# A change to a kernel

A Trainium2 kernel in raw Bass. Each change is traced through the code before it is run; then its result is given, and at the end why.

## The inputs

From the reference program:

~~~python
kernel_name = 'mk_decoder_preln_d1_seqx_r8_6d1da4'
~~~

The reference program's inputs, by name, type and shape:

~~~text
x: float32 [4, 512, 128]
ctx_1024: float32 [4, 77, 128]
mask_BxS2_ik0: int32 [4, 77]
L0_attn_Wq: float32 [128, 128]
L0_attn_bq: float32 [128]
L0_attn_Wk: float32 [128, 128]
L0_attn_bk: float32 [128]
L0_attn_Wv: float32 [128, 128]
L0_attn_bv: float32 [128]
L0_attn_Wo: float32 [128, 128]
L0_attn_bo: float32 [128]
L0_xattn_Wq: float32 [128, 128]
L0_xattn_bq: float32 [128]
L0_xattn_Wk: float32 [128, 128]
L0_xattn_bk: float32 [128]
L0_xattn_Wv: float32 [128, 128]
L0_xattn_bv: float32 [128]
L0_ffn_gate_weight: float32 [8, 128]
L0_ffn_w_gate: float32 [8, 64, 128]
L0_ffn_w_up: float32 [8, 64, 128]
L0_ffn_w_down: float32 [8, 128, 64]
L0_ffn_ws_gate: float32 [128, 128]
L0_ffn_ws_up: float32 [128, 128]
L0_ffn_ws_down: float32 [128, 128]
~~~

## The kernel

This version passes the check below. Parts that the changes do not touch are left out, as marked.

~~~python
import struct
from contextlib import ExitStack
import concourse.bass as bass
from concourse import mybir
ALU = mybir.AluOpType
ACT = mybir.ActivationFunctionType
AX_X = mybir.AxisListType.X
F32 = mybir.dt.float32
BF16 = mybir.dt.bfloat16
I32 = mybir.dt.int32
U32 = mybir.dt.uint32
P = 128
B = 4
N = 512
NT = N // P
H = 16
DK = P // H
NK = 77
E = 8
FC = 5
NPART = 3
QK = NPART * NPART * DK
ROWX = 96
KM = 96
KS = ROWX + NPART
KMX = ROWX + NPART
KSX = ROWX + 2 * NPART
SCALE = float(DK) ** -0.5
EPS = 1e-5
ROUTE = 2.5
TWO_ONES = struct.unpack("f", struct.pack("I", 0x3F803F80))[0]
START = 1
FAR = -1e30
MAX_TILES = [(qt, g, k) for qt, k in enumerate((4, 2, 1, 1)) for g in range(0, 4, k)]
NM = len(MAX_TILES)
XMAX_TILES = [(qt, h, n) for qt in range(NT) for h, n in ((0, 6), (6, 5), (11, 5))]
PIECES = ([[(g, 0, 0)] for g in range(4)]
          + [[(g, 1, 0), (g, 3, 384)] for g in range(4)]
          + [[(0, 2, 0), (1, 2, 256)], [(2, 2, 0), (3, 2, 256)]])
SETS = [(0, 4), (4, 8), (8, 10)]
GROUPS = [(half, e) for half in range(2) for e in range(2)]
SLOTS = 3 * len(GROUPS)
STEPS = 4
HEAD = SLOTS // 3
X_MAX = {(5, 0): (0, 1), (5, 1): (2, 3), (5, 2): (4, 5), (6, 0): (6, 7), (6, 1): (8, 9), (6, 2): (10, 11)}
X_SCORES = {(7, 2): (0,), (7, 3): (1,), (8, 0): (2, 3), (8, 1): (4, 5), (8, 2): (6, 7), (8, 3): (8, 9),
            (9, 0): (10,), (9, 1): (11,), (9, 2): (12,), (9, 3): (13,), (10, 0): (14,), (10, 1): (15,)}
X_VALUES = {(8, 2): 0, (9, 0): 1, (9, 3): 2, (10, 3): 3}
TPG = len(PIECES)
TILES = TPG * len(GROUPS)
POOL_TILES = (0, 3, 5, 8)
def heads(half, e):
    return slice(8 * half + e, 8 * half + 8, 2)
def head(half, e, g):
    return 8 * half + 2 * g + e
def on_pool(t):
    return t % TPG in POOL_TILES
def set_tiles(s):
    return range(TPG * (s // 3) + SETS[s % 3][0], TPG * (s // 3) + SETS[s % 3][1])
def applied_before(t, pool):
    return sum(on_pool(x) == pool for x in range(t + 1))
def kind_of(t):
    return 0 if t % TPG < 4 else 1 if t % TPG < 8 else 2
def first(b):
    return isinstance(b, int) and b == 0
BANK_USES = (4 + 4 * (NM + 1)) // 2
def front_uses(b):
    return 0 if first(b) else BANK_USES * b - 6
def max_uses(b, grp, last=False):
    if grp == 0:
        return BANK_USES * b + 2
    return BANK_USES * b + 8 + 6 * (grp - 1) + (2 if grp == 3 and not last else 0)
C_USES = 36
CT, KV, AT, OUT_PROJ, XNT, XQ, XMAX, XSCORE = 1, 2, 4, 5, 6, 7, 8, 20
HALF = (0, 3)
BETWEEN = (4, 6, 6, 6, 7)
def pairs_before(b, u):
    return 0 if first(b) else sum(n <= u for n in BETWEEN)
def c_uses(b, u):
    return (0 if first(b) else (C_USES // 2 + FC) * b - FC) + u // 2 + pairs_before(b, u)
def c_written(b, u):
    return (0 if first(b) else (C_USES + 2 * FC) * b - 2 * FC) + u + 2 * pairs_before(b, u) + 1
def between(b, c):
    return 0 if isinstance(b, int) and b == B - 1 else BETWEEN[c]
def e_uses(b, c, k):
    return (C_USES // 2 + FC) * (b + 1) - FC + (between(b, c) + 1 - k) // 2 + c
def e_written(b, c, k):
    return (C_USES + 2 * FC) * (b + 1) - 2 * FC + between(b, c) + 2 * c + k + 1
def s_tiles(i, j):
    tiles = set_tiles(i)
    return tiles[j:j + 1] if i % 3 < 2 else tiles if j == 0 else ()
GROUP_3 = {(5, 3): (0, 1), (6, 0): (2, 3), (6, 1): (4, 5), (6, 2): (6,), (6, 3): (7,),
           (7, 0): (8,), (7, 1): (9,), (7, 2): (10,)}
AHEAD = 4
def maxima(i, j):
    if 5 <= i < 8:
        return GROUP_3.get((i, j), ())
    if i % 3 < 2:
        n = AHEAD + 4 * (i % 3) + j
        return (n,) if n < NM else ()
    return (j,)
def max_group(s, i):
    grp = i // 3 + 1 + (i % 3 == 2)
    return s + grp // 4, grp % 4
def max_stage(i, last):
    return not (last and i >= SLOTS - 4)
def batches(engine, slot):
    def body(b, last=False):
        for i in range(HEAD, SLOTS):
            slot(i, s=b, c=None if first(b) else b - 1, last=last)
        for i in range(HEAD):
            slot(i, s=None if last else b + 1, c=b, e=None if first(b) else b - 1)
    for i in range(HEAD):
        slot(i, s=0)
# ... lines 115 to 122 left out
POOL_N, DVE_N = applied_before(TILES - 1, True), applied_before(TILES - 1, False)
def decoder_layer(nc, x, ctx_in, mask, w, bias_cols, bias_rows, wgu, wd, gate, squares, decay, sel, iota,
# ... lines 125 to 128 left out
    with ctx:
        def sb(name, shape, dt=F32):
            return ctx.enter_context(nc.sbuf_tensor(name, shape, dt))
        def sem(name):
            s = ctx.enter_context(nc.semaphore(name))
            counted.append(s)
            return s
        counted = []
        q_scr = nc.dram_tensor("q_scr", (NPART, P, N), BF16, kind="Internal").ap()
        k_scr = nc.dram_tensor("k_scr", (2 * NPART - 1, P, N), BF16, kind="Internal").ap()
        qx_scr = nc.dram_tensor("qx_scr", (NPART, P, N), BF16, kind="Internal").ap()
        mask_scr = nc.dram_tensor("mask_scr", (NPART, B, P), BF16, kind="Internal").ap()
        mx_scr = nc.dram_tensor("mx_scr", (NPART * 4, N), BF16, kind="Internal").ap()
        mxx_scr = nc.dram_tensor("mxx_scr", (NPART * H, N), BF16, kind="Internal").ap()
        kx_scr = nc.dram_tensor("kx_scr", (2 * NPART - 1, P, NK), BF16, kind="Internal").ap()
        w_sb = sb("w_sb", [P, 7, P])
        WQ, WK, WV, WO, WXQ, WXK, WXV = range(7)
# ... lines 146 to 188 left out
        at = sb("at", [P, NT, P])
# ... lines 190 to 235 left out
        bank = [ctx.enter_context(nc.psum_tensor(f"bank{i}", [P, N], F32)) for i in range(8)]
# ... lines 237 to 276 left out
        c_free = [sem("c_free0"), sem("c_free1")]
# ... lines 278 to 297 left out
            def _(sp):
                for s in counted:
                    sp.sem_inc(s, START)
        N_FIRST, N_W = 4, 8
        block = ctx.enter_context(nc.Block())
        @block.sync
        def _(sp):
# ... lines 305 to 319 left out
            def stack_rows(scr):
                return scr.rearrange("i (d h) t -> (i d) h t", h=H)
            def parts_out(b):
                sp.wait_ge(s_split, START + 6 * b + 6)
                sp.dma_start(q_scr.rearrange("i r t -> r i t"), q_part[:, :, :]).then_inc(scr_out, 16)
                sp.dma_start(k_scr[0:NPART].rearrange("i r t -> r i t"), k_part[:, :, :]).then_inc(scr_out, 16)
                sp.dma_start(k_scr[NPART:].rearrange("i r t -> r i t"), k_part[:, 0:NPART - 1, :])\
                  .then_inc(scr_out, 16)
# ... lines 328 to 337 left out
            def s_max_rows(b, grp, last):
                sp.wait_ge(mb_free[1], START + max_uses(b, grp, last) + NM // 2 + 1)
                sp.dma_start(mx_scr, mxT[:, :]).then_inc(max_row, 16)
                sp.wait_ge(max_row, START + 128 * b + 32 * grp + 16)
                sp.dma_start(Qs[ROWX:ROWX + NPART, heads(*GROUPS[grp]), :],
                             mx_scr.rearrange("(i h) t -> i h t", h=4)).then_inc(max_row, 16)
            def load_ctx(b):
                if not first(b):
                    sp.wait_ge(c_ready, START + c_written(b - 1, XMAX))
                sp.dma_start(cin[:, :], ctx_in[b]).then_inc(ctx_in_s, 16)
            def mask_row(b):
                sp.wait_ge(xpv_done, START + 4 * b)
                for i in reversed(range(NPART)):
                    sp.dma_start(Kx[ROWX + i:ROWX + i + 1, :, :],
                                 mask_scr[i:i + 1, bass.ds(b, 1), :].broadcast_to([1, H, P]))\
                      .then_inc(mask_rows, 16)
# ... lines 354 to 363 left out
            def x_queries(b):
                sp.wait_ge(x_split, START + 6 * b + 6)
                sp.dma_start(qx_scr.rearrange("i r t -> r i t"), qx_part[:, :, :]).then_inc(xscr_out, 16)
                sp.wait_ge(xscr_out, START + 48 * b + 48)
                for s in range(NPART):
                    row = DK * NPART * s
                    sp.dma_start(Qx[row:row + DK * NPART, :, :], stack_rows(qx_scr)).then_inc(xq_in, 16)
            def store_y(b):
                sp.wait_ge(y_ready, START + b + 1)
                sp.dma_start(out_v[b], yo[:, :, :]).then_inc(y_out, 16)
# ... lines 374 to 406 left out
        def _(pool):
            pool.memset(eps_sb[:, :], EPS)
            pool.memset(half_pow[:, :], -0.5).then_inc(preset, 1)
            def zero_rows(stack):
                return pool.memset(stack[0:ROWX, :, :].bitcast(F32), 0.0)
            def s_norm_step(b):
                pool.wait_ge(s_ln, START + 3 * b + 2)
                pool.tensor_tensor(ve[:, :], mv[:, :, 1], eps_sb[:, :], ALU.add).then_inc(s_rstd, 1)
                pool.wait_ge(s_rstd, START + 2 * b + 1)
                pool.tensor_tensor(rstd[:, :], ve[:, :], half_pow[:, :], ALU.pow).then_inc(s_rstd, 1)
            def s_bias(b):
                if not first(b):
                    pool.wait_ge(c_free[OUT_PROJ % 2], START + c_uses(b - 1, OUT_PROJ) + 1)
                pool.wait_ge(x_in, START + 16 * b + 16)
                pool.tensor_tensor(xb[:, :, :], xin[:, :, :], brow[:, 1:2, :].broadcast_to([P, NT, P]),
                                   ALU.add).then_inc(xb_done, 1)
            def s_values_in(b):
                pool.wait_ge(mb_free[1], START + front_uses(b) + 2)
                pool.wait_ge(pv_done, START + 12 * b)
                for e in range(2):
                    for t in range(NT):
                        v = v_sb[:, t].rearrange("p (g e d) -> p g e d", e=2, d=DK)[:, :, e, :]
                        bv = brow[:, 0].rearrange("p (g e d) -> p g e d", e=2, d=DK)[:, :, e, :]
                        last = pool.tensor_tensor(Vs[:, t, e:H:2, DK * e:DK * e + DK], v, bv, ALU.add)
                last.then_inc(v_in, 1)
            def x_norm_step(b, k):
                pool.wait_ge(x_ln, START + 6 * b + 3 * k + 2)
                pool.tensor_tensor(vex[:, :], mvx[:, :, 1], eps_sb[:, :], ALU.add).then_inc(x_rstd, 1)
                pool.wait_ge(x_rstd, START + 4 * b + 2 * k + 1)
                pool.tensor_tensor(rstdx[:, :], vex[:, :], half_pow[:, :], ALU.pow).then_inc(x_rstd, 1)
            def decay_tiles(b, s):
                for t in set_tiles(s):
                    if on_pool(t):
                        pool.wait_ge(exp_done, START + TILES * b + t + 1)
                        pool.tensor_tensor(Ps[:, t % TPG, :], Ps[:, t % TPG, :], dec[:, kind_of(t), :],
                                           ALU.mult).then_inc(dec_pool, 1)
# ... lines 443 to 481 left out
        def _(act):
            def copy(dst, src, signal):
                act.activation(dst, src, ACT.Copy).then_inc(signal, 1)
            def load_x(b):
                act.wait_ge(xb_done, START + b)
                act.wait_ge(s_ln, START + 3 * b)
                act.dma_start(xin[:, :, :], x_v[b]).then_inc(x_in, 16)
            def s_front(b):
                act.wait_ge(s_tr, START + b + 1)
                act.wait_ge(s_proj, START + 3 * b)
                copy(xnT[:, :], mx_bank[0][:, :], mb_free[0])
            def s_queries_keys(b):
                for i, part in ((0, q_part), (1, k_part)):
                    act.wait_ge(s_proj, START + 3 * b + 1 + i)
                    act.wait_ge(scr_out, START + 48 * b)
                    act.wait_ge(s_split, START + 6 * b)
                    ps = mx_bank[1 - i]
                    act.activation(qk_f[:, i, :], ps[:, :], ACT.Identity, bias=bcol[:, i:i + 1])
                    act.activation(part[:, 0, :], ps[:, :], ACT.Identity, bias=bcol[:, i:i + 1])\
                       .then_inc(mb_free[1 - i], 1)
            def s_max_row(b, grp):
                act.wait_ge(mx_tr, START + 4 * b + grp + 1)
                act.wait_ge(max_row, START + 128 * b + 32 * grp)
                copy(mxT[:, :], mx_bank[1][0:NPART * 4, 0:N // 2].bitcast(BF16), mb_free[1])
            def s_exp(b, i, t):
                act.wait_ge(sc_ready, START + TILES * b + t + 1)
                act.wait_ge(pv_done, START + (max(i - 2, 0) if first(b) else SLOTS * b + i - 2))
                act.activation(Ps[:, t % TPG, :], sc_bank[t % 2][:, :], ACT.Exp, scale=SCALE)\
                   .then_inc(exp_done, 1)
            def s_out(b, half):
                act.wait_ge(pv_done, START + SLOTS * b + 6 * half + 6)
                if not first(b):
                    act.wait_ge(c_ready, START + c_written(b - 1, XMAX))
                copy(Nh[:, half, :], s_bank[:, :], sb_free)
            def s_at(b):
                act.wait_ge(c_ready, START + c_written(b, AT))
                copy(atT[:, :], c_bank[AT % 2][:, :], c_free[AT % 2])
            def c_context(b):
                act.wait_ge(c_ready, START + c_written(b, CT))
                copy(cT[:, :], c_bank[CT % 2][:, 0:NK], c_free[CT % 2])
            def c_keys(b):
                act.wait_ge(c_ready, START + c_written(b, KV))
                act.wait_ge(xscr_out, START + 48 * b)
                act.activation(kx_f[:, :], c_bank[KV % 2][:, 0:NK], ACT.Identity, bias=bcol[:, 3:4])
                act.activation(kx_part[:, 0, :], c_bank[KV % 2][:, 0:NK], ACT.Identity, bias=bcol[:, 3:4])\
                   .then_inc(kx_ready, 1)
            def c_norm(b):
                act.wait_ge(c_ready, START + c_written(b, XNT))
                copy(xn2T[:, :], c_bank[XNT % 2][:, :], c_free[XNT % 2])
            def c_queries(b):
                act.wait_ge(c_ready, START + c_written(b, XQ))
                act.activation(qx_f[:, :], c_bank[XQ % 2][:, :], ACT.Identity, bias=bcol[:, 2:3])
                act.activation(qx_part[:, 0, :], c_bank[XQ % 2][:, :], ACT.Identity, bias=bcol[:, 2:3])\
                   .then_inc(c_free[XQ % 2], 1)
            def c_max_row(b):
                act.wait_ge(xb_ready, START + 10 * b + 1)
                act.wait_ge(xmax_row, START + 32 * b)
                copy(mxxT[:, :], x_bank[0:NPART * H, 0:N // 2].bitcast(BF16), xb_free)
                act.wait_ge(xb_free, START + 8 * b + 1)
                act.dma_start(mxx_scr, mxxT[:, :]).then_inc(xmax_row, 16)
            def c_max_stack(b):
                act.wait_ge(xmax_row, START + 32 * b + 16)
                act.dma_start(Qx[ROWX + NPART:ROWX + 2 * NPART, :, :], mxx_scr.rearrange("(i h) t -> i h t", h=H))\
                   .then_inc(xmax_row, 16)
            def c_exp(b, t):
                u = XSCORE + t
                act.wait_ge(c_ready, START + c_written(b, u))
                act.wait_ge(xpv_done, START + 4 * b + max(t // 4 - 1, 0))
                act.activation(Px[:, t % 8, :], c_bank[u % 2][:, :], ACT.Exp, scale=SCALE)\
                   .then_inc(c_free[u % 2], 1)
            def c_out(b, half):
                act.wait_ge(xpv_done, START + 4 * b + 2 * half + 2)
                copy(Nx[:, half, :], x_bank[:, :], xb_free)
            def experts_in(b):
                act.wait_ge(xb_ready, START + 10 * b + 4)
                copy(xeT[:, :], x_bank[:, :], xb_free)
            def logits(b):
                act.wait_ge(xb_ready, START + 10 * b + 5)
                act.activation(eg[:, :, :], x_bank[:, 0:NT * E].rearrange("p (t e) -> p t e", e=E),
                               ACT.Exp, scale=-1.0).then_inc(xb_free, 1)
            def expert(b, c):
                act.wait_ge(c_ready, START + e_written(b, c, 0))
                act.activation(th[:, :], c_bank[0][:, :], ACT.Tanh, scale=0.5).then_inc(tanh_done, 1)
            def weights(b):
                act.wait_ge(xb_ready, START + 10 * b + 6)
                copy(combT[0:NPART * E, :], x_bank[0:NPART * E, 0:N // 2].bitcast(BF16), xb_free)
            def slot(i, s=None, c=None, e=None, last=False):
                for j in range(STEPS):
                    at = (i, j)
                    if s is not None:
                        for t in s_tiles(i, j):
                            s_exp(s, i, t)
                        if i % 3 == 2 and j == 0 and not (last and i == 11):
                            s_max_row(s + (i == 11), (i // 3 + 1) % 4)
                        if at == (6, 2):
                            s_out(s, 0)
                        elif not last:
                            if at == (4, 0):
                                load_x(s + 1)
                            elif at == (5, 0):
                                s_front(s + 1)
                            elif at == (5, 1):
                                s_queries_keys(s + 1)
                    if c is not None:
                        for t in X_SCORES.get(at, ()):
                            c_exp(c, t)
                        if at == (0, 2):
                            s_out(c, 1)
                            c_context(c)
                        elif at == (0, 3):
                            c_keys(c)
# ... lines 593 to 604 left out
                        elif at == (10, 3):
                            c_out(c, 1)
                    if e is not None:
                        if at == (0, 1):
                            experts_in(e)
                        elif at == (0, 3):
                            logits(e)
                        elif at == (1, 0):
                            expert(e, 0)
                        elif at == (2, 0):
                            weights(e)
                            expert(e, 1)
                        elif at == (2, 2):
                            expert(e, 2)
                        elif at == (2, 3):
                            expert(e, 3)
                        elif at == (3, 0):
                            expert(e, 4)
            act.wait_ge(first_in, 16 * N_FIRST)
            s_front(0)
            s_queries_keys(0)
            s_max_row(0, 0)
            act.wait_ge(preset, 6)
            batches(act, slot)
        @block.vector
        def _(dve):
            def carry(i):
                dve.memset(spare[0:1, i:i + 1], 0.0)
            def norm_stats(src, st, m, steps, at):
                for t in range(NT):
                    last = dve.bn_stats(st[:, t, :], src[:, t, :])
                last.then_inc(steps, 1)
                dve.wait_ge(steps, START + at + 1)
                carry(0)
                for t in range(NT):
                    last = dve.bn_aggr(m[:, t, :], st[:, t, :])
                last.then_inc(steps, 1)
            def norm_apply(src, m, r, dst, steps, at, scale_sem, scale_at):
                dve.wait_ge(steps, START + at + 2)
                dve.wait_ge(scale_sem, START + scale_at)
                for t in range(NT):
                    last = dve.tensor_scalar(dst[:, t, :], src[:, t, :], m[:, t, 0:1], r[:, t:t + 1],
                                             ALU.subtract, ALU.mult)
                last.then_inc(steps, 1)
            def s_stats(b):
                dve.wait_ge(x_in, START + 16 * b + 16)
                norm_stats(xin, stats, mv, s_ln, 3 * b)
            def s_apply(b):
                dve.wait_ge(s_tr, START + b)
                norm_apply(xin, mv, rstd, xn, s_ln, 3 * b, s_rstd, 2 * b + 2)
            def s_front(b):
                n = front_uses(b)
                dve.wait_ge(scr_out, START + 48 * b)
                for i, part in ((0, q_part), (1, k_part)):
                    dve.wait_ge(mb_free[1 - i], START + n + 1 + i)
                    dve.tensor_tensor(qk_r[:, i, :], qk_f[:, i, :], part[:, 0, :], ALU.subtract)\
                       .then_inc(s_split, 1)
                for i, part in ((0, q_part), (1, k_part)):
                    dve.wait_ge(s_split, START + 6 * b + 1 + i)
                    dve.tensor_copy(part[:, 1, :], qk_r[:, i, :]).then_inc(s_split, 1)
                for i, part in ((0, q_part), (1, k_part)):
                    dve.wait_ge(s_split, START + 6 * b + 3 + i)
                    dve.tensor_tensor(part[:, 2, :], qk_r[:, i, :], part[:, 1, :], ALU.subtract)\
                       .then_inc(s_split, 1)
            def s_value_rows(b):
                dve.wait_ge(s_proj, START + 3 * b + 3)
                dve.wait_ge(v_in, START + b)
                dve.tensor_copy(v_sb[:, :, :], mx_bank[1][:, :].rearrange("p (t d) -> p t d", d=P))\
                   .then_inc(mb_free[1], 1)
            def s_max(b, grp, n, last):
                base = max_uses(b, grp, last)
                qt, g, k = MAX_TILES[n]
                dve.wait_ge(max_ready, START + 4 * NM * b + NM * grp + n + 1)
                if n == 0:
                    dve.wait_ge(mx_split, START + 16 * b + 4 * grp)
                w = P * (qt + 1)
                dve.tensor_reduce(mx[:, qt, g:g + k],
                                  mx_bank[n % 2][:, 0:k * w].rearrange("p (h k) -> p h k", k=w),
                                  axis=AX_X, op=ALU.max, negate=True).then_inc(mb_free[n % 2], 1)
                if n == NM - 1:
                    dve.wait_ge(mb_free[0], START + base + (NM + 1) // 2)
                    dve.wait_ge(mb_free[1], START + base + NM // 2)
                    dve.wait_ge(mx_tr, START + 4 * b + grp)
                    split(mx, mx_r, mx_part, mx_split, 16 * b + 4 * grp)
            def split(src, rest, part, steps, at):
                dve.tensor_copy(part[:, :, 0, :], src[:, :, :]).then_inc(steps, 1)
                dve.wait_ge(steps, START + at + 1)
                dve.tensor_tensor(rest[:, :, :], src[:, :, :], part[:, :, 0, :], ALU.subtract).then_inc(steps, 1)
                dve.wait_ge(steps, START + at + 2)
                dve.tensor_copy(part[:, :, 1, :], rest[:, :, :]).then_inc(steps, 1)
                dve.wait_ge(steps, START + at + 3)
                dve.tensor_tensor(part[:, :, 2, :], rest[:, :, :], part[:, :, 1, :], ALU.subtract)\
                   .then_inc(steps, 1)
            def s_decay(b, t):
                if not on_pool(t):
                    dve.wait_ge(exp_done, START + TILES * b + t + 1)
                    dve.tensor_tensor(Ps[:, t % TPG, :], Ps[:, t % TPG, :], dec[:, kind_of(t), :],
                                      ALU.mult).then_inc(dec_dve, 1)
# ... lines 703 to 715 left out
            def s_tail(b, half):
                u = HALF[half]
                if half:
                    dve.wait_ge(c_free[HALF[0] % 2], START + c_uses(b, HALF[0]) + 1)
                normalise(b, half, c_bank[u % 2], den, at, c_ready, c_written(b, u), s_norm, 2 * b + half,
                          c_free[u % 2])
            def s_result(b):
                dve.wait_ge(c_ready, START + c_written(b, OUT_PROJ))
                dve.wait_ge(xb_done, START + b + 1)
                dve.wait_ge(x_norm, START + 3 * b)
                dve.tensor_tensor(x1[:, :, :], c_bank[OUT_PROJ % 2][:, :].rearrange("p (t d) -> p t d", d=P),
                                  xb[:, :, :], ALU.add).then_inc(c_free[OUT_PROJ % 2], 1)
            def c_keys(b):
                dve.wait_ge(kx_ready, START + b + 1)
                dve.wait_ge(xpv_done, START + 4 * b)
                for e in range(2):
                    src = c_bank[KV % 2][0:NK, P:2 * P].rearrange("p (g e d) -> p g e d", e=2, d=DK)[:, :, e, :]
                    bv = brow[0:NK, 2, :].rearrange("p (g e d) -> p g e d", e=2, d=DK)[:, :, e, :]
                    last = dve.tensor_tensor(Vx[0:NK, e:H:2, DK * e:DK * e + DK], src, bv, ALU.add)
                last.then_inc(c_free[KV % 2], 1)
                dve.tensor_tensor(kx_r[:, :], kx_f[:, :], kx_part[:, 0, :], ALU.subtract).then_inc(x_split, 1)
                dve.wait_ge(x_split, START + 6 * b + 1)
                dve.tensor_copy(kx_part[:, 1, :], kx_r[:, :]).then_inc(x_split, 1)
                dve.wait_ge(x_split, START + 6 * b + 2)
                dve.tensor_tensor(kx_part[:, 2, :], kx_r[:, :], kx_part[:, 1, :], ALU.subtract)\
                   .then_inc(x_split, 1)
            def c_stats(b):
                dve.wait_ge(c_free[OUT_PROJ % 2], START + c_uses(b, OUT_PROJ) + 1)
                norm_stats(x1, statsx, mvx, x_ln, 6 * b)
            def c_apply(b):
                norm_apply(x1, mvx, rstdx, xn2, x_ln, 6 * b, x_rstd, 4 * b + 2)
            def c_front(b):
                dve.wait_ge(c_free[XQ % 2], START + c_uses(b, XQ) + 1)
                dve.tensor_tensor(qx_r[:, :], qx_f[:, :], qx_part[:, 0, :], ALU.subtract).then_inc(x_split, 1)
                dve.wait_ge(x_split, START + 6 * b + 4)
                dve.tensor_copy(qx_part[:, 1, :], qx_r[:, :]).then_inc(x_split, 1)
                dve.wait_ge(x_split, START + 6 * b + 5)
                dve.tensor_tensor(qx_part[:, 2, :], qx_r[:, :], qx_part[:, 1, :], ALU.subtract)\
                   .then_inc(x_split, 1)
            def c_max(b, n):
                qt, h, k = XMAX_TILES[n]
                u = XMAX + n
                dve.wait_ge(c_ready, START + c_written(b, u))
                dve.tensor_reduce(mxx[:, qt, h:h + k],
                                  c_bank[u % 2][:, 0:k * NK].rearrange("p (h k) -> p h k", k=NK),
                                  axis=AX_X, op=ALU.max, negate=True).then_inc(c_free[u % 2], 1)
            def c_max_split(b):
                for k in range(2):
                    dve.wait_ge(c_free[k], START + c_uses(b, XSCORE))
                split(mxx, mxx_r, mxx_part, xmx_split, 4 * b)
            def c_tail(b, half):
                if half:
                    dve.wait_ge(xb_free, START + 8 * b + 4)
                normalise(b, half, x_bank, denx, atx, xb_ready, 10 * b + 2 + half, x_norm,
                          3 * b + half, xb_free)
            def c_result(b):
                dve.wait_ge(xb_free, START + 8 * b + 5)
                dve.wait_ge(y_ready, START + b)
                dve.tensor_tensor(x2[:, :, :], x1[:, :, :], atx[:, :, :], ALU.add).then_inc(x_norm, 1)
                dve.wait_ge(x_norm, START + 3 * b + 3)
                norm_stats(x2, statsx, mvx, x_ln, 6 * b + 3)
# ... lines 777 to 793 left out
            def routing_weights(b):
                at = 12 * b
                dve.wait_ge(g_step, START + at + 4)
                dve.tensor_copy(topf[:, :, :], topi[:, :, 0:2])
                dve.reciprocal(wsum[:, :, :], wsum[:, :, :]).then_inc(g_step, 1)
                dve.wait_ge(g_step, START + at + 5)
                dve.scalar_tensor_tensor(topw[:, :, :], top[:, :, 0:2], ROUTE, wsum[:, :, :].broadcast_to([P, NT, 2]),
                                         ALU.mult, ALU.mult).then_inc(g_step, 1)
                dve.wait_ge(g_step, START + at + 6)
                for k in range(2):
                    for t in range(NT):
                        last = dve.tensor_scalar(comb[:, k, t, :], iota_sb[:, :], topf[:, t, k:k + 1],
                                                 topw[:, t, k:k + 1], ALU.is_equal, ALU.mult)
                last.then_inc(g_step, 1)
                dve.wait_ge(g_step, START + at + 7)
                dve.tensor_tensor(comb_f[:, :, :], comb[:, 0], comb[:, 1], ALU.add).then_inc(g_step, 1)
            def routing_split(b):
                at = 12 * b
                dve.wait_ge(g_step, START + at + 8)
                split(comb_f, comb_r, comb_part, g_step, at + 8)
            def expert(b, c):
                dve.wait_ge(tanh_done, START + FC * b + c + 1)
                dve.scalar_tensor_tensor(ga[:, :], th[:, :], 1.0, c_bank[0][:, :],
                                         ALU.add, ALU.mult).then_inc(c_free[0], 1)
                dve.wait_ge(c_ready, START + e_written(b, c, 1))
                dve.wait_ge(c_free[0], START + e_uses(b, c, 0) + 1)
                dve.scalar_tensor_tensor(hm[:, c, :], ga[:, :], 0.5, c_bank[1][:, :],
                                         ALU.mult, ALU.mult).then_inc(c_free[1], 1)
            def expert_weight(b, c):
                if c < FC - 1:
                    dve.wait_ge(xb_ready, START + 10 * b + 7 + c)
                    dve.wait_ge(c_free[1], START + e_uses(b, c, 1) + 1)
                    dve.tensor_tensor(hm[:, c, :], hm[:, c, :], x_bank[:, :], ALU.mult)\
                       .then_inc(gate_done, 1)
            def result(b):
                dve.wait_ge(down_done, START + b + 1)
                dve.wait_ge(y_out, START + 16 * b)
                dve.tensor_tensor(yo[:, :, :], x_bank[:, :].rearrange("p (t d) -> p t d", d=P), x2[:, :, :],
                                  ALU.add).then_inc(y_ready, 1)
            def slot(i, s=None, c=None, e=None, last=False):
                for j in range(STEPS):
                    at = (i, j)
                    if s is not None:
                        if at == (5, 2) and not last:
                            s_value_rows(s + 1)
                        if max_stage(i, last):
                            for n in maxima(i, j):
                                s_max(*max_group(s, i), n, last)
                        if at == (5, 3) and not last:
                            s_front(s + 1)
                        if j:
                            for t in s_tiles(i, j - 1):
                                s_decay(s, t)
                        if j == STEPS - 1:
                            for t in s_tiles(i, j):
                                s_decay(s, t)
                        if not last:
                            if at == (4, 2):
                                s_stats(s + 1)
                            elif at == (4, 3):
                                s_apply(s + 1)
                    if c is not None:
                        for n in X_MAX.get(at, ()):
                            c_max(c, n)
                        if at == (0, 1):
                            s_tail(c, 0)
                        elif at == (0, 3):
                            c_keys(c)
                            s_tail(c, 1)
                        elif at == (2, 0):
                            s_result(c)
                            c_stats(c)
                        elif at == (2, 3):
                            c_apply(c)
                        elif at == (3, 3):
                            c_front(c)
                        elif at == (6, 2):
                            c_max_split(c)
                        elif at == (11, 0):
# ... lines 873 to 878 left out
                    if e is not None:
                        if at == (1, 0):
                            routing(e)
                        elif at == (1, 1):
                            expert(e, 0)
                        elif at == (1, 2):
                            routing_weights(e)
                        elif at == (1, 3):
                            routing_split(e)
                        elif at == (2, 1):
                            expert(e, 1)
                            expert_weight(e, 0)
                        elif at == (2, 2):
                            expert_weight(e, 1)
                        elif at == (2, 3):
                            expert(e, 2)
                            expert_weight(e, 2)
                        elif at == (3, 0):
                            expert(e, 3)
                            expert_weight(e, 3)
                        elif at == (3, 1):
                            expert(e, 4)
                        elif at == (3, 3):
                            result(e)
            dve.memset(Ks[0:ROWX, :, :].bitcast(F32), 0.0).then_inc(set_up, 1)
            s_stats(0)
            s_apply(0)
            dve.wait_ge(first_in, 16 * N_FIRST)
            dve.tensor_copy(id_b[:, :], id_f)
            dve.tensor_copy(diag_b[:, :], diag_f).then_inc(set_up, 1)
# ... lines 909 to 914 left out
            dve.wait_ge(preset, 4)
            for n in range(NM):
                s_max(0, 0, n, False)
            for n in range(AHEAD):
                s_max(0, 1, n, False)
            dve.wait_ge(mask_in, 16)
# ... lines 921 to 938 left out
        def _(pe):
            def mm(dst, lhsT, rhs, start=True, stop=True):
                return pe.matmul(dst, lhsT, rhs, start=start, stop=stop, skip_group_check=True)
            def s_front(b):
                n = front_uses(b)
                pe.wait_ge(s_ln, START + 3 * b + 3)
                pe.wait_ge(mb_free[0], START + n)
                for t in range(NT):
                    last = pe.transpose(mx_bank[0][:, P * t:P * t + P], xn[:, t, :], id_f)
                last.then_inc(s_tr, 1)
            def s_project(b):
                n = front_uses(b)
                pe.wait_ge(mb_free[0], START + n + 1)
                pe.wait_ge(mb_free[1], START + n)
                mm(mx_bank[1][:, :], w_sb[:, WQ, :], xnT[:, :]).then_inc(s_proj, 1)
                mm(mx_bank[0][:, :], w_sb[:, WK, :], xnT[:, :]).then_inc(s_proj, 1)
                pe.wait_ge(mb_free[1], START + n + 1)
                for t in range(NT):
                    last = mm(mx_bank[1][:, P * t:P * t + P], xnT[:, P * t:P * t + P], w_sb[:, WV, :])
                last.then_inc(s_proj, 1)
            def s_max(b, grp, n, last):
                half, e = GROUPS[grp]
                qt, g0, k = MAX_TILES[n]
                w = P * (qt + 1)
                if n == 0:
                    pe.wait_ge(stack_in[half], START + 96 * b + 96)
                pe.wait_ge(mb_free[n % 2], START + max_uses(b, grp, last) + n // 2)
                for i in range(k):
                    h = head(half, e, g0 + i)
                    mm(mx_bank[n % 2][:, w * i:w * i + w], Qs[0:KM, h, P * qt:P * qt + P],
                       Ks[0:KM, h, 0:w], stop=False)
                    ins = mm(mx_bank[n % 2][:, w * i + w - P:w * i + w], id_b[:, :], diag_b[:, :],
                             start=False)
                ins.then_inc(max_ready, 1)
            def s_max_turn(b, grp, last):
                pe.wait_ge(mx_split, START + 16 * b + 4 * grp + 4)
                pe.wait_ge(mb_free[1], START + max_uses(b, grp, last) + NM // 2)
                for t in range(NT):
                    ins = pe.transpose(mx_bank[1][:, P // 2 * t:P // 2 * (t + 1)].bitcast(BF16),
                                       mx_part[:, t].rearrange("p i h -> p (i h)"), id_b[:, :])
                ins.then_inc(mx_tr, 1)
            def s_scores(b, t):
# ... lines 981 to 983 left out
                if t >= 2:
                    pe.wait_ge(exp_done, START + TILES * b + t - 1)
                else:
                    pe.wait_ge(exp_done, START + TILES * b)
                for g, kt, c in PIECES[t % TPG]:
# ... lines 989 to 993 left out
            def s_values(b, s):
# ... lines 995 to 1002 left out
                for i, g, kt, c in sorted(pieces, key=lambda p: (p[2], p[1])):
                    h = head(half, e, g)
                    w = N - P * kt
                    last = mm(s_bank[32 * g:32 * g + 32, P * kt:N], Vs[:, kt, h, :], Ps[:, i, c:c + w],
                              start=(e == 0 and kt == 0), stop=(e == 1 and kt == 2))
                last.then_inc(pv_done, 1)
            def c_use(b, u):
                pe.wait_ge(c_free[u % 2], START + c_uses(b, u))
                return c_bank[u % 2]
            def s_tail(b, half):
                pe.wait_ge(sb_free, START + 2 * b + 1 + half)
                ps = c_use(b, HALF[half])
                for t in range(NT):
                    last = pe.transpose(ps[:, P * t:P * t + P], Nh[:, half, P * t:P * t + P], id_f)
                last.then_inc(c_ready, 1)
            def s_at(b):
                pe.wait_ge(c_free[HALF[1] % 2], START + c_uses(b, HALF[1]) + 1)
                ps = c_use(b, AT)
                for t in range(NT):
                    last = pe.transpose(ps[:, P * t:P * t + P], at[:, t, :], id_f)
                last.then_inc(c_ready, 1)
            def s_out_proj(b):
                pe.wait_ge(c_free[AT % 2], START + c_uses(b, AT) + 1)
                ps = c_use(b, OUT_PROJ)
                for t in range(NT):
                    last = mm(ps[:, P * t:P * t + P], atT[:, P * t:P * t + P], w_sb[:, WO, :])
                last.then_inc(c_ready, 1)
            def c_context(b):
                ps = c_use(b, CT)
                pe.wait_ge(ctx_in_s, START + 16 * b + 16)
                pe.transpose(ps[:, 0:NK], cin[:, :], sq_f[0:NK, 0, 0:NK]).then_inc(c_ready, 1)
            def c_keys(b):
                pe.wait_ge(c_free[CT % 2], START + c_uses(b, CT) + 1)
                ps = c_use(b, KV)
                mm(ps[:, 0:NK], w_sb[:, WXK, :], cT[:, :])
                mm(ps[0:NK, P:2 * P], cT[:, :], w_sb[:, WXV, :]).then_inc(c_ready, 1)
            def c_norm(b):
                pe.wait_ge(x_ln, START + 6 * b + 3)
                ps = c_use(b, XNT)
                for t in range(NT):
                    last = pe.transpose(ps[:, P * t:P * t + P], xn2[:, t, :], id_f)
                last.then_inc(c_ready, 1)
            def c_queries(b):
                pe.wait_ge(c_free[XNT % 2], START + c_uses(b, XNT) + 1)
                ps = c_use(b, XQ)
                mm(ps[:, :], w_sb[:, WXQ, :], xn2T[:, :]).then_inc(c_ready, 1)
# ... lines 1049 to 1059 left out
            def c_max_turn(b):
                pe.wait_ge(xmx_split, START + 4 * b + 4)
                pe.wait_ge(y_ready, START + b)
                for t in range(NT):
                    last = pe.transpose(x_bank[:, P // 2 * t:P // 2 * (t + 1)].bitcast(BF16),
                                        mxx_part[:, t].rearrange("p i h -> p (i h)"), id_b[:, :])
                last.then_inc(xb_ready, 1)
            def c_score(b, t):
                if t == 0:
                    pe.wait_ge(xmax_row, START + 32 * b + 32)
                h = head(t // 8, t // 4 % 2, t % 4)
                ps = c_use(b, XSCORE + t)
                mm(ps[:, :], Kx[0:KSX, h, :], Qx[0:KSX, h, :]).then_inc(c_ready, 1)
            def c_values(b, v):
                for k in range(2):
                    pe.wait_ge(c_free[k], START + c_uses(b, XSCORE + 4 * v) + 2)
                if v % 2 == 0:
                    pe.wait_ge(xb_free, START + 8 * b + 1 + v // 2)
                for g in range(4):
                    last = mm(x_bank[32 * g:32 * g + 32, :], Vx[:, head(v // 2, v % 2, g), :],
                              Px[:, 4 * (v % 2) + g, :], start=v % 2 == 0, stop=v % 2 == 1)
                last.then_inc(xpv_done, 1)
            def c_tail(b, half):
                pe.wait_ge(xb_free, START + 8 * b + 3 + half)
                for t in range(NT):
                    last = pe.transpose(x_bank[:, P * t:P * t + P], Nx[:, half, P * t:P * t + P], id_f)
                last.then_inc(xb_ready, 1)
            def experts_in(b):
                pe.wait_ge(x_ln, START + 6 * b + 6)
                pe.wait_ge(xb_free, START + 8 * b + 5)
                for t in range(NT):
                    last = pe.transpose(x_bank[:, P * t:P * t + P], xe[:, t, :], id_f)
                last.then_inc(xb_ready, 1)
            def logits(b):
                pe.wait_ge(xb_free, START + 8 * b + 6)
                for t in range(NT):
                    last = mm(x_bank[:, E * t:E * t + E], xeT[:, P * t:P * t + P], gate_sb[:, :])
                last.then_inc(xb_ready, 1)
            def expert(b, c):
                for k, w in enumerate((wgu_sb[:, 0], wgu_sb[:, 1])):
                    pe.wait_ge(c_free[k], START + e_uses(b, c, k))
                    mm(c_bank[k][:, :], w[:, P * c:P * c + P], xeT[:, :]).then_inc(c_ready, 1)
            def weights(b):
                pe.wait_ge(g_step, START + 12 * b + 12)
                pe.wait_ge(xb_free, START + 8 * b + 7)
                for t in range(NT):
                    last = pe.transpose(x_bank[:, P // 2 * t:P // 2 * (t + 1)].bitcast(BF16),
                                        comb_part[:, t].rearrange("p i e -> p (i e)"), id_b[:, :])
                last.then_inc(xb_ready, 1)
            def expert_weight(b, c):
                if c:
                    pe.wait_ge(gate_done, START + 4 * b + c)
                else:
                    pe.wait_ge(xb_free, START + 8 * b + 8)
                mm(x_bank[:, :], sel_b[:, c, :], combT[:, :]).then_inc(xb_ready, 1)
            def experts_out(b):
                pe.wait_ge(gate_done, START + 4 * b + 4)
                pe.wait_ge(c_free[1], START + e_uses(b, FC - 1, 1) + 1)
                for t in range(NT):
                    for c in range(FC):
                        last = mm(x_bank[:, P * t:P * t + P], hm[:, c, P * t:P * t + P], wd_sb[:, c, :],
                                  start=c == 0, stop=c == FC - 1)
                last.then_inc(down_done, 1)
            def slot(i, s=None, c=None, e=None, last=False):
                for j in range(STEPS):
                    at = (i, j)
                    if s is not None:
                        for t in s_tiles(i, j):
                            s_scores(s, t)
                        if i and j == 1:
                            s_values(s, i - 1)
                        if at == (10, 3) and not last:
                            s_max_turn(s + 1, 0, last)
                        elif at in ((2, 0), (5, 0), (8, 0)):
                            s_max_turn(s, i // 3 + 1, last)
                        if not last:
                            if at == (5, 0):
                                s_front(s + 1)
                            elif at == (5, 1):
                                s_project(s + 1)
                        if max_stage(i, last):
                            for n in maxima(i, j):
                                s_max(*max_group(s, i), n, last)
                    if c is not None:
                        for n in X_MAX.get(at, ()):
                            c_max(c, n)
                        if at in X_VALUES:
                            c_values(c, X_VALUES[at])
# ... lines 1148 to 1151 left out
                        elif at == (0, 1):
                            s_values(c, SLOTS - 1)
                            c_context(c)
                        elif at == (0, 2):
                            c_keys(c)
                        elif at == (0, 3):
                            s_tail(c, 1)
                        elif at == (1, 1):
                            s_at(c)
                        elif at == (1, 3):
                            s_out_proj(c)
                        elif at == (3, 0):
                            c_norm(c)
                        elif at == (3, 2):
                            c_queries(c)
                        elif at == (6, 3):
                            c_max_turn(c)
                        elif at == (11, 0):
                            c_tail(c, 0)
                        elif at == (11, 1):
                            c_tail(c, 1)
                    if e is not None:
                        if at == (0, 0):
                            experts_in(e)
                        elif at == (0, 2):
                            logits(e)
                        elif at == (1, 0):
                            expert(e, 0)
                        elif at == (2, 0):
                            weights(e)
                            expert(e, 1)
                        elif at == (2, 1):
                            expert_weight(e, 0)
                        elif at == (2, 2):
                            expert_weight(e, 1)
                            expert(e, 2)
                        elif at == (2, 3):
                            expert_weight(e, 2)
                            expert(e, 3)
                        elif at == (3, 0):
                            expert_weight(e, 3)
                            expert(e, 4)
                        elif at == (3, 2):
                            experts_out(e)
            pe.wait_ge(first_in, 16 * N_FIRST)
            s_front(0)
            s_project(0)
            pe.wait_ge(set_up, 2)
            for n in range(NM):
                s_max(0, 0, n, False)
            s_max_turn(0, 0, False)
            for n in range(AHEAD):
                s_max(0, 1, n, False)
            pe.wait_ge(w_in, 16 * N_W)
# ... lines 1206 to 1208 left out
def kernel(**inputs):
# ... lines 1210 to 1219 left out
    def by_dim(w):
        return w.reshape(*w.shape[:-1], H, DK).swapaxes(-1, -2).reshape(w.shape)
    arrays = {
        "x": a["x"], "ctx_in": a["ctx_1024"], "mask": a["mask_BxS2_ik0"],
# ... lines 1224 to 1235 left out
        "iota": np.tile(np.arange(E, dtype=np.float32), (P, 1)),
# ... lines 1237 to 1239 left out
    args = {k: nc.dram_tensor(k, v.shape, mybir.dt.from_np(v.dtype), kind="ExternalInput").ap()
            for k, v in arrays.items()}
    out = nc.dram_tensor("out", (B, N, P), F32, kind="ExternalOutput").ap()
    decoder_layer(nc, out=out, **args)
    return run(nc, [arrays], core_ids=[0]).results[0]["out"]
~~~

## The check

Each version is built for the chip and then run in the instruction-level simulator with its race detector on. The run must end, and the outputs must be finite and agree with the reference within bounds. A version can fail by a data race, a semaphore race, a deadlock, NaN or inf, wrong values, a read of memory that it has not written, or a refusal by the build. The simulator fills memory that was never written with NaN and refuses most reads of bytes that still belong to an earlier tile.

## Change 1, to the kernel above

~~~diff
--- before.py
+++ after.py
@@ -89,15 +89,14 @@
 def s_tiles(i, j):
     tiles = set_tiles(i)
     return tiles[j:j + 1] if i % 3 < 2 else tiles if j == 0 else ()
-GROUP_3 = {(5, 3): (0, 1), (6, 0): (2, 3), (6, 1): (4, 5), (6, 2): (6,), (6, 3): (7,),
-           (7, 0): (8,), (7, 1): (9,), (7, 2): (10,)}
+GROUP_3 = {(6, 0): (0, 1), (6, 1): (2, 3), (6, 2): (4, 5), (6, 3): (6, 7), (7, 0): (8,), (7, 1): (9,), (7, 2): (10,)}
 AHEAD = 4
 def maxima(i, j):
     if 5 <= i < 8:
         return GROUP_3.get((i, j), ())
     if i % 3 < 2:
-        n = AHEAD + 4 * (i % 3) + j
-        return (n,) if n < NM else ()
+        n = AHEAD + 5 * (i % 3) + j
+        return tuple(range(n, min(n + 1 + (i % 3 == 0 and j == 3), NM)))
     return (j,)
 def max_group(s, i):
     grp = i // 3 + 1 + (i % 3 == 2)
@@ -578,9 +577,9 @@
                         elif not last:
                             if at == (4, 0):
                                 load_x(s + 1)
-                            elif at == (5, 0):
+                            elif at == (5, 1):
                                 s_front(s + 1)
-                            elif at == (5, 1):
+                            elif at == (5, 2):
                                 s_queries_keys(s + 1)
                     if c is not None:
                         for t in X_SCORES.get(at, ()):
@@ -611,14 +610,15 @@
                             logits(e)
                         elif at == (1, 0):
                             expert(e, 0)
+                        elif at == (1, 3):
+                            expert(e, 1)
                         elif at == (2, 0):
                             weights(e)
-                            expert(e, 1)
-                        elif at == (2, 2):
+                        elif at == (2, 1):
                             expert(e, 2)
                         elif at == (2, 3):
                             expert(e, 3)
-                        elif at == (3, 0):
+                        elif at == (3, 1):
                             expert(e, 4)
             act.wait_ge(first_in, 16 * N_FIRST)
             s_front(0)
@@ -834,12 +834,12 @@
                 for j in range(STEPS):
                     at = (i, j)
                     if s is not None:
-                        if at == (5, 2) and not last:
+                        if at == (5, 3) and not last:
                             s_value_rows(s + 1)
                         if max_stage(i, last):
                             for n in maxima(i, j):
                                 s_max(*max_group(s, i), n, last)
-                        if at == (5, 3) and not last:
+                        if at == (6, 0) and not last:
                             s_front(s + 1)
                         if j:
                             for t in s_tiles(i, j - 1):
@@ -885,18 +885,20 @@
                             routing_weights(e)
                         elif at == (1, 3):
                             routing_split(e)
+                        elif at == (2, 0):
+                            expert(e, 1)
                         elif at == (2, 1):
-                            expert(e, 1)
                             expert_weight(e, 0)
                         elif at == (2, 2):
+                            expert(e, 2)
                             expert_weight(e, 1)
                         elif at == (2, 3):
-                            expert(e, 2)
                             expert_weight(e, 2)
                         elif at == (3, 0):
                             expert(e, 3)
+                        elif at == (3, 1):
                             expert_weight(e, 3)
-                        elif at == (3, 1):
+                        elif at == (3, 2):
                             expert(e, 4)
                         elif at == (3, 3):
                             result(e)
@@ -1133,9 +1135,9 @@
                         elif at in ((2, 0), (5, 0), (8, 0)):
                             s_max_turn(s, i // 3 + 1, last)
                         if not last:
-                            if at == (5, 0):
+                            if at == (5, 1):
                                 s_front(s + 1)
-                            elif at == (5, 1):
+                            elif at == (5, 2):
                                 s_project(s + 1)
                         if max_stage(i, last):
                             for n in maxima(i, j):
@@ -1177,21 +1179,22 @@
                             logits(e)
                         elif at == (1, 0):
                             expert(e, 0)
+                        elif at == (1, 3):
+                            expert(e, 1)
                         elif at == (2, 0):
                             weights(e)
-                            expert(e, 1)
                         elif at == (2, 1):
                             expert_weight(e, 0)
+                            expert(e, 2)
                         elif at == (2, 2):
                             expert_weight(e, 1)
-                            expert(e, 2)
                         elif at == (2, 3):
                             expert_weight(e, 2)
                             expert(e, 3)
-                        elif at == (3, 0):
+                        elif at == (3, 1):
                             expert_weight(e, 3)
                             expert(e, 4)
-                        elif at == (3, 2):
+                        elif at == (3, 3):
                             experts_out(e)
             pe.wait_ge(first_in, 16 * N_FIRST)
             s_front(0)
~~~

### Trace

1. The hunks in order.
- `GROUP_3` and `maxima`: which of the NM max tiles fall in which step (mx_bank 0/1, `max_ready`, `mb_free`).
- ACT `s_front`/`s_queries_keys` one step later (mx_bank, `mb_free`).
- ACT expert: c=1 to (1,3), c=2 to (2,1), c=4 to (3,1) (c_bank[0], `tanh_done`, `c_ready`).
- DVE `s_value_rows` to (5,3), `s_front` to (6,0).
- DVE experts: 1 to (2,0), 2 to (2,2), 3 at (3,0) with its weight moved to (3,1), 4 to (3,2) (hm, c_bank, `c_free`, `gate_done`).
- PE `s_front`/`s_project` to (5,1)/(5,2).
- PE experts: 1 to (1,3), 2 to (2,1), 4 and weight 3 to (3,1), `experts_out` to (3,3).

2. Is every max tile covered once? `MAX_TILES` has 1+2+4+4, so NM = 11. Slot i%3==0 gives n = 4, 5, 6 and, at j=3, `range(7, 9)` = 7, 8. Slot i%3==1 starts at 4+5 = 9 and gives 9, 10, then empty ranges, since for n = 11 `range(11, min(12, 11))` is empty. Slot i%3==2 gives 0 to 3. The new `GROUP_3` lists 0 to 10 once, in order. PE and DVE both call `maxima`, so the tile order agrees. Closed.

3. Does the moved front still match its bank counts? BANK_USES = (4+48)//2 = 26. Group 2 begins at `max_uses(b,2)` = 26b+14, and eleven tiles plus the turn add 6 per bank, giving 26b+20 = `front_uses(b+1)` = 26(b+1)-6. The group 2 turn is at PE (5,0), the front at (5,1), and the projection at (5,2). Group 3 starts at 26b+22, after two front uses per bank. Bank 0: `xnT` copy, then the key copy. Bank 1: the query copy, then the value rows at DVE (5,3). Group 3's first PE tile is now at (6,0), after all of them in program order, and its wait on `mb_free` closes the reuse.

4. Can the new front order stall? PE (5,2) `s_project` waits for the ACT copy at (5,1), and its value matmuls wait for ACT's query copy at (5,2). DVE (5,3) waits for `s_proj`. At DVE (6,0) `s_max` runs before `s_front`, and PE's tiles 0 and 1 need the `mb_free` counts (and tile 0 the `stack_in` count that group 2's tile 0 already waited for), not `s_split`. No cycle appears here.

5. Do the c_bank positions still agree with `BETWEEN = (4, 6, 6, 6, 7)`? PE order in a batch with e: u=0, CT, KV, u=3, expert 0 at (1,0), AT at (1,1), OUT_PROJ then expert 1 at (1,3), experts 2 and 3 at (2,1) and (2,3), XNT at (3,0), expert 4 at (3,1), XQ at (3,2). Preceding c uses are 4, 6, 6, 6, 7. `e_written` and `e_uses` keep the right numbers.

6. What does PE's expert 1 wait for at its new place? `pe.wait_ge(c_free[k], START + e_uses(b, c, k))`. With base X = 23(b+1)-5, k=0 needs X + (6+1)//2 + 1 = X+4: frees of u=0, KV, expert 0's gate and AT. k=1 needs X + 6//2 + 1 = X+4: frees of CT, u=3, expert 0's second half and OUT_PROJ. The cross-check `c_uses(c, OUT_PROJ)` = X + 5//2 + 1 = X+3, and its release brings X+4. So the k=1 matmul at PE (1,3) cannot be issued until OUT_PROJ's bank is released.

7. Who releases OUT_PROJ? Only DVE `s_result`, by `.then_inc(c_free[OUT_PROJ % 2], 1)`, called at `elif at == (2, 0): s_result(c)`. In DVE `slot`, the `if s is not None` part of the step comes first, then c, then e. So what does DVE do in step (2,0) before `s_result`?

8. For (2,0), `maxima(2, 0)` is `(j,)` = (0,), and `max_group(s, 2)` gives grp = 0+1+1 = 2. `max_stage` is true. DVE therefore first runs `s_max(s, 2, 0, ...)`, with `dve.wait_ge(max_ready, START + 4 * NM * b + NM * grp + n + 1)` = START + 44s + 23. Only PE's `s_max` increments `max_ready`, once per tile.

9. How far has PE got? Before (2,0) it has issued group 0 (11) and group 1 (11) of batch s, that is 44s+22. The 23rd is issued in PE step (2,0), after the `s_max_turn` for group 1. PE executes its stream in order and is still in step (1,3), at expert 1's k=1 wait. AHEAD does not help: group 2's tile 0 belongs to slot 2, and slot 1 supplies only tiles 9 and 10 of group 1.

10. The cycle is then: PE (1,3) waits for `c_free[1]` = X+4, which DVE gives in `s_result` at (2,0); DVE (2,0) waits before that for `max_ready` = 44s+23, which PE gives at (2,0), behind its own blocked wait. Could another queue break it? `c_free[1]` counts only releases of c_bank[1] uses; the uses up to OUT_PROJ have one release each, and no later use exists yet. ACT and Pool cannot supply either count.

11. Does a trip have s, c and e together? `batches` is partly left out, but its printed `body` calls `slot(i, s=None if last else b + 1, c=b, e=None if first(b) else b - 1)` over the head slots. With B = 4, a middle batch such as b=1 has s=2, c=1, e=0. In the first body e is None, so it passes; in the last one s is None.

12. Was the cycle absent with expert 1 at PE (2,0)? There PE runs the turn and `s_max` in the s part of (2,0), before the expert's wait, so DVE gets its 23rd tile and reaches `s_result`. The move to (1,3) itself makes the crossing.

13. Remaining places. Expert 2 at PE (2,1) waits for DVE expert 1 at (2,0), after that step's s part, already served. Expert 3 at (2,3) waits for DVE (2,2). `c_norm` at PE (3,0) needs expert 3's gate released at DVE (3,0), and PE issues tile 4 at (3,0) before `c_norm`. Expert 4 at (3,1) needs DVE expert 3 at (3,0). `gate_done` reaches 3 at DVE (2,3) before weight 3, and 4 at (3,1) before `experts_out` at (3,3). No further fault.

14. Weighing: data counts and bank order hold throughout, so no race or wrong value is expected to come earlier. The PE/DVE crossing in the first middle batch holds on every schedule, because both queues keep their own program order. The forecast is a hang there, with PE on `c_free[1]` and DVE on `max_ready`.

Verdict before the run: it deadlocks (chance of passing: 3 in 100).

### Result

The version deadlocked.

~~~text
DeadlockException: Deadlock detected!
simulate(): machine quiescent with 10 timeline(s) still parked — deadlock:
  Core 0: ACT waits for PE, PE waits for ACT.
  The program has branches, so an instruction said to be still to come may never run.
  Core 0: ACT is stuck at I-1339 (RegisterAlu, just before kernel.py:508): sc_ready (Sem124) is 89 and must be >= 90. PE I-4028 (Matmult, kernel.py:943) adds 1 on each pass of its loop, and PE is stuck in that loop at I-4845; 65 more instructions would add to it.
  Core 0: PE is stuck at I-4845 (Matmult, kernel.py:943): c_free1 (Sem137) is 22 and must be >= 23. ACT I-1085 (Activation, kernel.py:549) adds 1 on each pass of its loop, and ACT is stuck in that loop at I-1339; 64 more instructions would add to it.
  Core 0: PL is stuck at I-606 (TensorTensor, kernel.py:440): exp_done (Sem125) is 89 and must be >= 90. ACT I-915 (Activation, kernel.py:508) adds 1 on each pass of its loop, and ACT is stuck in that loop at I-1339; 65 more instructions would add to it.
  Core 0: DVE is stuck at I-2763 (RegisterAlu, just before kernel.py:681): max_ready (Sem118) is 111 and must be >= 112. PE I-4035 (Matmult, kernel.py:943) adds 1 on each pass of its loop, and PE is stuck in that loop at I-4845; 56 more instructions would add to it.
  Core 0: SP is stuck at I-337 (DMACopy, kernel.py:339): mb_free1 (Sem120) is 66 and must be >= 67. ACT I-968 (Activation, kernel.py:483) adds 1 on each pass of its loop, and ACT
~~~

## Trying a fix

Steps 6 to 10 found this. With s=2, e=0, PE's expert 1 at (1,3) needs c_free1 at 23 (22 reached), while DVE at (2,0) needs max_ready at 112 (111). ACT's sc_ready 90, tile 8, is behind the same PE wait.

~~~diff
--- before.py
+++ after.py
@@ -1180,8 +1180,7 @@
                         elif at == (1, 0):
                             expert(e, 0)
-                        elif at == (1, 3):
-                            expert(e, 1)
                         elif at == (2, 0):
                             weights(e)
+                            expert(e, 1)
                         elif at == (2, 1):
                             expert_weight(e, 0)
~~~

PE now issues group 2's tile 0 before expert 1, so DVE reaches `s_result`. `BETWEEN` still holds: no c_bank use changes order. ACT's `expert(e, 1)` stays at (1,3) and waits for PE (2,0); scores 8 and 9, the turn and `weights` need only earlier ACT work. The left-out SP order around the later `s_front` and the Pool order likely fit, and remain the risk. Chance of passing: 88 in 100.

The patched version failed with a data race.

~~~text
RaceCondition: Single-core race (core 0)
WRITE(ga) without proper synchronization with prior op READ(ga) which is DVE instruction #763, but this WRITE is only synchronized with DVE instructions through #762.
Prior Instruction I-3152 : DVE TensorScalarPtr wait:S[c_free0]>=70 out=[dt.float32@hm_set+512:[[2560, 128], [1, 512]]] in=[dt.float32@ga_set:[[512, 128], [1, 512]], 0.5, dt.float32@bank6_set:[[512, 128], [1, 512]]] op0=AluOpType.mult reverse0=False op1=AluOpType.mult reverse1=False apply_transpose=False is_tensor_scalar_addr=False is_scalar_tensor_tensor=True is_tensor_tensor_scan=False negate_second_output=False  update:S[c_free1]++1
[cut]
~~~

### A second try, on top of the first

The first try's cause held: the deadlock is gone, and a race it hid now shows. The message is cut after the prior instruction. That one reads `ga` and writes `hm` at +512, so c=1; its c_free0 of 70 gives e=2 (1+64+5), likely the last body, with s None. The change put DVE's `expert(e, 2)` before `expert_weight(e, 1)` at (2,2). That weight's c_free[1] wait had fenced expert 1's read from expert 2's write of `ga`; weight 0's wait covers only expert 0. In middle batches tile 2's `max_ready`, issued behind PE's expert 2, orders the two. Experts 1, 3 and 4 are covered by OUT_PROJ's `c_ready` and weights 2 and 3. A wait inside `expert` supplies the missing order for every c and keeps the new sequence.

~~~diff
--- before.py
+++ after.py
@@ -814,4 +814,6 @@
             def expert(b, c):
                 dve.wait_ge(tanh_done, START + FC * b + c + 1)
+                if c:
+                    dve.wait_ge(c_free[1], START + e_uses(b, c - 1, 1) + 1)
                 dve.scalar_tensor_tensor(ga[:, :], th[:, :], 1.0, c_bank[0][:, :],
                                          ALU.add, ALU.mult).then_inc(c_free[0], 1)
~~~

The wait counts exactly through the previous expert's second operation: X+3 to X+7 for the four later experts, with c=2 at X+5. That increment is DVE's own earlier one, so no new cycle arises. Later releases of bank 1 follow the counted ones, so no semaphore race is expected. Left-out Pool and SP code, or another ordering lost only in the last batch, remains the risk. Chance of passing: 88 in 100.

The patched version passed the check.

The run confirms both repairs together: the cycle and the `ga` race are gone in the simulator; the patched version was not run on a chip. The patch cures both faults. It gives up PE's placement of expert 1 at (1,3), so ACT's `expert(e, 1)` there now waits for PE (2,0). The new wait is needed at c=2; at c=1, 3 and 4 other waits already gave that order. The second try's account of these waits holds for e up to 2. For e=3, whose call must stand in the left-out part of `batches`, `between` is 0: no `c` uses come between the experts, the new wait counts X+1 to X+4, and what orders expert 1's write of `ga` is the `g_step` waits in `routing_weights` and `routing_split`, not OUT_PROJ's `c_ready`. No printed place shows another slip. The first try's forecast looked for risk in left-out SP and Pool order and missed the race that the printed lines show.

## Why change 1 failed

Each stream passes its waits in program order. So the release that a moved call needs must not stand, on the other engine, behind work that the moved call now holds back. That rule comes from the code. The Trainium skill's architecture page gives each engine its own stream, synchronised only by semaphores, so a chip would hang too (not run).

The second rule concerns a shared buffer: the next write of `ga` needs an order after the last read of it, and a wait may give that order although it was placed for another purpose. The `c_free[1]` wait in `expert_weight` is there for `hm`, yet it also separated two experts' uses of `ga`. Before the change, weights 0 and 1 both stood between experts 1 and 2. A middle batch kept another order through PE, which the last body lacks because s is None there.

The trace in hindsight. The forecast was right, and by the right cause. Steps 6 to 10 decided it. Step 12 names what protected the passing kernel: the s part of PE (2,0) issued the tile before the expert's wait. Step 11 rested partly on `batches`, which is partly left out; the printed counts confirm s=2. Step 13 looked only for stalls among the later experts and missed that DVE's expert 2 had moved ahead of `expert_weight(e, 1)` and its `c_free[1]` wait. Its "No further fault" does not hold for `ga`. Step 14 expected only that no race would come before the hang, and none did: the first experts to show it were those of e=2, in the last body, where s is None, and the first run stopped well before that.

To carry over. When a call that takes a shared PSUM bank moves to an earlier step on one engine, find which engine releases the bank's preceding use. Then list every wait that engine meets before the release, and check that none needs, directly or through another engine, work the first engine issues after its moved call. When two calls on one engine swap places, check also which buffers the waits inside them had been protecting, in the first and last batch as well as the middle ones.
